# A change to a kernel

A Trainium2 kernel in Tile. Each change is traced through the code before it is run; then its result is given, and at the end why.

## The inputs

From the reference program:

~~~python
kernel_name = 'mk_adj_resnorm_d2_adj_512_c99611'
def setup_inputs(seed: int = 0):
    np.random.seed(seed)
    _w = jnp.asarray
    def _rec_inputs():
        import jax
        import jax.numpy as jnp
        _gk = jax.random.key(seed)
        x = -0.0002928 + 1 * jax.random.normal(jax.random.fold_in(_gk, 1), (128, 128, 512), jnp.float32)
        _a = jax.random.bernoulli(jax.random.fold_in(_gk, 2), 0.125, (128, 128, 128))
        adj = _a
        return x, adj
    x, adj = _rec_inputs()
    def _L0_gnn_setup():
        import jax, jax.numpy as jnp
        import numpy as np
        QUERY_DIM = 512
        HEADS = 4
        DIM_HEAD = 64
        INNER = HEADS * DIM_HEAD
        B, N = (4, 2048)
        key = jax.random.key(seed)
        ks = jax.random.split(key, 6)
        s = 1.0 / np.sqrt(QUERY_DIM)
        x = jax.random.normal(ks[0], (B, N, QUERY_DIM), dtype=jnp.float32)
        adjacency_mask = jax.random.randint(ks[1], (B, N, N), 0, 2) > 0
        Wq = jax.random.normal(ks[2], (QUERY_DIM, INNER), dtype=jnp.float32) * s
        Wk = jax.random.normal(ks[3], (QUERY_DIM, INNER), dtype=jnp.float32) * s
        Wv = jax.random.normal(ks[4], (QUERY_DIM, INNER), dtype=jnp.float32) * s
        Wo = jax.random.normal(ks[5], (INNER, QUERY_DIM), dtype=jnp.float32) * (1.0 / np.sqrt(INNER))
        bo = jnp.zeros((QUERY_DIM,), dtype=jnp.float32)
        return {'x': x, 'adjacency_mask': adjacency_mask, 'Wq': Wq, 'Wk': Wk, 'Wv': Wv, 'Wo': Wo, 'bo': bo}
    _L0_gnn_all = _L0_gnn_setup()
    _L0_gnn_in = {k: v for k, v in _L0_gnn_all.items() if k in ('Wq', 'Wk', 'Wv', 'Wo', 'bo', )}
    del _L0_gnn_all
    def _L1_gnn_setup():
        import jax, jax.numpy as jnp
        import numpy as np
        EMB = 512
        HEADS = 8
        HEAD_DIM = 64
        INNER = HEADS * HEAD_DIM
        B, S = (2, 2048)
        SCALE = HEAD_DIM ** (-0.5)
        MIN_SCORE = -1000000000.0
        LN_EPS = 1e-05
        key = jax.random.key(seed)
        ks = jax.random.split(key, 6)
        x = jax.random.normal(ks[0], (B, S, EMB), dtype=jnp.float32)
        graph_mask = jax.random.uniform(ks[1], (B, S, S)) < 0.05
        gamma = jnp.ones((EMB,), jnp.float32)
        beta = jnp.zeros((EMB,), jnp.float32)
        w_qkv = jax.random.normal(ks[2], (3 * INNER, EMB), jnp.float32) * EMB ** (-0.5)
        w_out = jax.random.normal(ks[3], (EMB, INNER), jnp.float32) * INNER ** (-0.5)
        b_out = jnp.zeros((EMB,), jnp.float32)
        return {'x': x, 'graph_mask': graph_mask, 'gamma': gamma, 'beta': beta, 'w_qkv': w_qkv, 'w_out': w_out, 'b_out': b_out}
    _L1_gnn_all = _L1_gnn_setup()
    _L1_gnn_in = {k: v for k, v in _L1_gnn_all.items() if k in ('gamma', 'beta', 'w_qkv', 'w_out', 'b_out', )}
    del _L1_gnn_all
    return {
        "x": x,
        "adj": adj,
        "L0_gnn_Wq": _L0_gnn_in["Wq"],
        "L0_gnn_Wk": _L0_gnn_in["Wk"],
        "L0_gnn_Wv": _L0_gnn_in["Wv"],
        "L0_gnn_Wo": _L0_gnn_in["Wo"],
        "L0_gnn_bo": _L0_gnn_in["bo"],
        "L1_gnn_gamma": _L1_gnn_in["gamma"],
        "L1_gnn_beta": _L1_gnn_in["beta"],
        "L1_gnn_w_qkv": _L1_gnn_in["w_qkv"],
        "L1_gnn_w_out": _L1_gnn_in["w_out"],
        "L1_gnn_b_out": _L1_gnn_in["b_out"],
    }
~~~

## The kernel

This version passes the check below.

~~~python
from contextlib import ExitStack
import numpy as np
import concourse.bass as bass
import concourse.tile as tile
from concourse import mybir
from concourse._compat import with_exitstack
from concourse.masks import make_identity
F32 = mybir.dt.float32
U8 = mybir.dt.uint8
AF = mybir.ActivationFunctionType
ALU = mybir.AluOpType
AX = mybir.AxisListType
PSUM = bass.MemoryType.PSUM
P = 128
D = 64
G = 2
EPS = 1e-5
NEG0 = -float(np.finfo(np.float32).max)
NEG1 = -1e9
SCALE = D ** -0.5
@with_exitstack
def kernel_body(ctx: ExitStack, tc: tile.TileContext, x, adj, wq, wk, wv, wo, bo,
                            gamma, beta, w_qkv, w_out, b_out, out):
    nc = tc.nc
    B, N, E = x.shape
    KC = E // P
    NG = B // G
    T = G * N
    INNER = (wq.shape[1], w_out.shape[1])
    HEADS = (INNER[0] // D, INNER[1] // D)
    const = ctx.enter_context(tc.tile_pool(name="const", bufs=1))
    one = ctx.enter_context(tc.tile_pool(name="one", bufs=1))
    two = ctx.enter_context(tc.tile_pool(name="two", bufs=2))
    three = ctx.enter_context(tc.tile_pool(name="three", bufs=3))
    six = ctx.enter_context(tc.tile_pool(name="six", bufs=6))
    dram = ctx.enter_context(tc.tile_pool(name="dram", bufs=2, space=bass.MemoryType.DRAM))
    ps_mm = ctx.enter_context(tc.tile_pool(name="ps_mm", bufs=4, space=PSUM))
    ps_st = ctx.enter_context(tc.tile_pool(name="ps_st", bufs=1, space=PSUM))
    ctx.enter_context(tc.manual_schedule())
    def mm_tile(name):
        return ps_mm.tile([P, 512], F32, tag="mm", name=name)
    later, latest = [], []
    def flush(what=later):
        while what:
            what.pop(0)()
    R, M = {}, {}
    spare = []
    def spare_rows(pool, tag, n):
        rows_n = pool.tile([P, n, E], F32, tag=tag, name=f"raw_{tag}_{len(spare)}")
        spare.extend(rows_n[:, i] for i in range(n))
    for i in range(4):
        spare_rows(six, "r", 2)
    for tag, n in (("qk1", 4), ("v1", 2), ("xT1", 2)):
        spare_rows(one, tag, n)
    def load(g):
        if g >= NG:
            return
        R[g] = six.tile([P, G, E], F32, tag="r", name=f"r_{g}")
        M[g] = six.tile([P, G, N], U8, tag="m", name=f"m_{g}")
        nc.sync.dma_start(R[g], x[g * G:(g + 1) * G].rearrange("b n e -> n b e"))
        nc.sync.dma_start(M[g], adj[g * G:(g + 1) * G].rearrange("b i j -> i b j"))
    R[0] = six.tile([P, G, E], F32, tag="r", name="r_0")
    M[0] = six.tile([P, G, N], U8, tag="m", name="m_0")
    for b in range(G):
        nc.sync.dma_start(R[0][:, b], x[b])
    ident = const.tile([P, P], F32, name="ident")
    make_identity(nc, ident)
    eye = const.tile([P, P], U8, name="eye")
    nc.vector.tensor_copy(eye, ident)
    mhalf = const.tile([P, 4], F32, name="mhalf")
    nc.gpsimd.memset(mhalf, -0.5)
    HF = INNER[0] // 2
    w0 = const.tile([P, KC, 2, 3, HF], F32, name="w0")
    ws0 = const.tile([P, 3, KC // 2, 3, HF], F32, name="ws0")
    for h in range(2):
        for i, w in enumerate((wq, wk, wv)):
            nc.sync.dma_start(w0[:, :, h, i, :], w[:, h * HF:(h + 1) * HF].rearrange("(c p) f -> p c f", p=P))
    nc.sync.dma_start(M[0], adj[:G].rearrange("b i j -> i b j"))
    load(1)
    wo0 = const.tile([P, INNER[0] // P, E], F32, name="wo0")
    nc.sync.dma_start(wo0, wo.rearrange("(c p) f -> p c f", p=P))
    bias0 = const.tile([P, E], F32, name="bias0")
    nc.sync.dma_start(bias0, bo[None, :].to_broadcast([P, E]))
    bias1 = const.tile([P, E], F32, name="bias1")
    w1 = const.tile([P, KC, 3 * INNER[1]], F32, name="w1")
    wo1 = const.tile([P, INNER[1] // P, E], F32, name="wo1")
    gb_raw = const.tile([2 * KC, P], F32, name="gb_raw")
    gb = const.tile([P, 2 * KC], F32, name="gb")
    setup = []
    def load_transposed(dst, src, name, scaled=0):
        rows, cols = src.shape
        raws = []
        for r in range(rows // P):
            raw = spare.pop(0)
            nc.sync.dma_start(raw, src[r * P:(r + 1) * P, :])
            raws.append(raw)
        def part(r):
            raw = raws[r]
            pt = mm_tile(f"{name}t_{r}")
            for c in range(cols // P):
                nc.tensor.transpose(pt[:, c * P:(c + 1) * P], raw[:, c * P:(c + 1) * P], ident)
            to = dst[:, :, r * P:(r + 1) * P]
            pt = pt.rearrange("p (c f) -> p c f", f=P)
            if r * P < scaled:
                nc.scalar.activation(to, pt, AF.Copy, scale=SCALE)
            elif r % 2:
                nc.scalar.copy(to, pt)
            else:
                nc.vector.tensor_copy(to, pt)
        setup.extend(lambda r=r: part(r) for r in range(rows // P))
    nc.sync.dma_start(gb_raw[:KC], gamma.rearrange("(c p) -> c p", p=P))
    nc.sync.dma_start(gb_raw[KC:], beta.rearrange("(c p) -> c p", p=P))
    def turn_gamma_beta():
        pt = mm_tile("gb_t")
        nc.tensor.transpose(pt[:, :2 * KC], gb_raw, ident[:2 * KC, :2 * KC])
        nc.vector.tensor_copy(gb, pt[:, :2 * KC])
    I1 = INNER[1]
    KH = KC // 2
    w1qk = w1[:, :, :2 * I1].rearrange("p c (t h f) -> p c t h f", t=2, h=2)
    w1v = w1[:, :, 2 * I1:].rearrange("p c (h f) -> p c h f", h=2)
    wsqk = const.tile([P, 3, KH, 2, I1 // 2], F32, name="wsqk")
    wsv = const.tile([P, 3, KH, I1 // 2], F32, name="wsv")
    def combine(eng, *sets):
        for n in range(4):
            for b11, b12, b21, b22, t2, t3, t4 in sets:
                o, a, b = ((b12, b12, b11), (t2, b22, b12), (t3, t2, b11), (t4, b21, t2))[n]
                eng.tensor_tensor(o, a, b, op=ALU.subtract)
    def weight_sums(w, ws):
        sets = []
        for c in range(KH):
            if w is w1qk:
                quarters = [w[:, d, :, h] for d in (c, KH + c) for h in range(2)]
            else:
                quarters = [w[:, d, h] for d in (c, KH + c) for h in range(2)]
            sets.append((*quarters, *(ws[:, i, c] for i in range(3))))
        combine(nc.vector, *sets)
    def weight_sums_0(eng, lo, hi):
        combine(eng, tuple(t.rearrange("p c t f -> p c (t f)") for t in (
            *(w0[:, c:c + KH, h, lo:hi] for c in (0, KH) for h in range(2)),
            *(ws0[:, i, :, lo:hi] for i in range(3)))))
    WSO = tuple(const.tile([P, 3, i // P // 2, E // 2], F32, name=f"wso{l}") for l, i in enumerate(INNER))
    def weight_sums_out(l):
        hk = INNER[l] // P // 2
        w = (wo0, wo1)[l]
        combine(nc.vector, (*(w[:, c:c + hk, h * E // 2:(h + 1) * E // 2] for c in (0, hk) for h in range(2)),
                            *(WSO[l][:, i] for i in range(3))))
    load_transposed(w1, w_qkv, "w_qkv", scaled=INNER[1])
    setup.append(turn_gamma_beta)
    load_transposed(wo1, w_out, "w_out")
    setup.append(setup.pop(-3))
    nc.sync.dma_start(bias1, b_out[None, :].to_broadcast([P, E]))
    WO = (wo0, wo1)
    RATIO, XT, QK, V, QKV = {}, {}, {}, {}, {}
    def put(t, name):
        scr = dram.tile(list(t.shape), F32, tag=name.split("_")[0], name=name)
        nc.sync.dma_start(scr, t)
        return scr
    def fetch(dst, scr):
        src = scr.rearrange("(a r) q x -> r q a x", r=32)
        for q in range(4):
            nc.sync.dma_start(dst[32 * q:32 * q + 32], src[:, q])
    SCR, RAW = {}, {}
    def turn(l, g):
        if not 0 <= g < NG:
            return
        t = one.tile([P, 4, G * KC * 32], F32, tag="turned", bufs=2, name=f"turned{l}_{g}")
        for b in range(G):
            nc.vector.transpose(t.rearrange("p a (b c i) -> p a b c i", b=G, c=KC)[:, :, b],
                                R[g][:, b].rearrange("p (c a i) -> p a c i", a=4, i=32))
        SCR[l] = put(t, f"scr{l}_{g}")
    def arrive(l, g):
        if not 0 <= g < NG:
            return
        RAW[l] = one.tile([P, 4, G, KC, 32], F32, tag="raw", name=f"raw{l}_{g}")
        fetch(RAW[l].rearrange("p a b c i -> p a (b c i)"), SCR[l])
    def transposed(g):
        xT = XT[0, g] = one.tile([P, KC, T], F32, tag="xT0", name=f"xT0_{g}")
        for b in range(G):
            pt = mm_tile(f"xt{g}_{b}")
            for c in range(KC):
                nc.tensor.transpose(pt[:, c * N:(c + 1) * N], R[g][:, b, c * P:(c + 1) * P], ident)
            (nc.scalar.copy, nc.vector.tensor_copy)[b](xT[:, :, b * N:(b + 1) * N],
                                                       pt.rearrange("p (c n) -> p c n", c=KC))
        if g > 0:
            sums(0, g)
    def in_order(g):
        if not 0 <= g < NG:
            return
        xT = XT[0, g] = one.tile([P, KC, T], F32, tag="xT0", name=f"xT0_{g}")
        for b in range(G):
            nc.scalar.copy(xT[:, :, b * N:(b + 1) * N].rearrange("p c (a j) -> p a c j", a=4),
                           RAW[0][:, :, b])
    def finish(g, half):
        if not 0 <= g < NG:
            return
        raw = RAW[1]
        if half == 0:
            XT[1, g] = one.tile([P, KC, T], F32, tag="xT1", name=f"xT1_{g}")
        xT = XT[1, g]
        for c in range(half * KH, (half + 1) * KH):
            nc.scalar.activation(xT[:, c, :].rearrange("p (b a j) -> p b a j", b=G, a=4),
                                 raw[:, :, :, c, :].rearrange("p a b j -> p b a j"),
                                 AF.Identity, bias=gb[:, KC + c:KC + c + 1], scale=gb[:, c:c + 1])
        if half == 1:
            sums(1, g)
    def finish_direct(g):
        xT = XT[1, g] = one.tile([P, KC, T], F32, tag="xT1", name=f"xT1_{g}")
        for b in range(G):
            pt = mm_tile(f"ht{g}_{b}")
            for c in range(KC):
                nc.tensor.transpose(pt[:, c * N:(c + 1) * N], R[g][:, b, c * P:(c + 1) * P], ident)
            for c in range(KC):
                o, i = xT[:, c, b * N:(b + 1) * N], pt[:, c * N:(c + 1) * N]
                scale, bias = gb[:, c:c + 1], gb[:, KC + c:KC + c + 1]
                if b == 0:
                    nc.scalar.activation(o, i, AF.Identity, bias=bias, scale=scale)
                else:
                    nc.vector.tensor_scalar(o, i, scale, bias, op0=ALU.mult, op1=ALU.add)
        sums(1, g)
    def sums(l, g):
        if not 0 <= g < NG:
            return
        xs = XS[l, g] = one.tile([P, 4, KH, N], F32, tag=f"xs{l}", name=f"xs{l}_{g}")
        halves_sums(xs, XT[l, g].rearrange("p (h c) (b n) -> p b h c n", h=2, b=2))
    def halves_sums(xs, a):
        s1, s2, s3, s4 = (xs[:, i] for i in range(4))
        for o, a0, a1, op in ((s1, a[:, 1, 0], a[:, 1, 1], ALU.add),
                              (s2, s1, a[:, 0, 0], ALU.subtract),
                              (s4, a[:, 0, 1], s2, ALU.subtract),
                              (s3, a[:, 0, 0], a[:, 1, 0], ALU.subtract)):
            nc.gpsimd.tensor_tensor(o, a0, a1, op=op)
    XS, ACC, EV = {}, {}, {}
    INTO = {1: ("a", True), 2: ("c", True), 6: ("a", False), 5: ("f", True), 7: ("a", False),
            4: ("a", False), 3: ("f", False)}
    def product(kind, g, i):
        if not 0 <= g < NG:
            return
        xT = XT[1, g].rearrange("p (h c) (b n) -> p b h c n", h=2, b=2)
        xs = XS[1, g]
        left = {1: xT[:, 0, 0], 2: xT[:, 0, 1], 3: xs[:, 3], 4: xT[:, 1, 1], 5: xs[:, 0],
                6: xs[:, 1], 7: xs[:, 2]}[i]
        w, ws = (w1qk, wsqk) if kind == "qk" else (w1v, wsv)
        def right(c):
            return {1: lambda: w[:, c, :, 0] if kind == "qk" else w[:, c, 0],
                    2: lambda: w[:, KH + c, :, 0] if kind == "qk" else w[:, KH + c, 0],
                    3: lambda: w[:, KH + c, :, 1] if kind == "qk" else w[:, KH + c, 1],
                    4: lambda: ws[:, 2, c], 5: lambda: w[:, c, :, 1] if kind == "qk" else w[:, c, 1],
                    6: lambda: ws[:, 0, c], 7: lambda: ws[:, 1, c]}[i]()
        which, first = INTO[i]
        if first and which == "c":
            ACC[kind, which] = mm_tile(f"{kind}{which}_{g}")
        elif first:
            ACC[kind, which] = ps_st.tile([P, 512], F32, tag=which, name=f"{kind}{which}_{g}")
        acc = ACC[kind, which]
        if kind == "qk":
            todo = [(acc[:, (t * 2 + j) * P:(t * 2 + j + 1) * P], right(c)[:, t, j * P:(j + 1) * P],
                     left[:, c], c) for t in range(2) for j in range(2) for c in range(KH)]
        else:
            todo = [(acc[:, :I1 // 2], left[:, c], right(c), c) for c in range(KH)]
        for n, (o, lhsT, rhs, c) in enumerate(todo):
            nc.tensor.matmul(o, lhsT, rhs, start=first and n == 0, stop=n == len(todo) - 1,
                             skip_group_check=True)
        taken(kind, g, i, acc)
    def taken(kind, g, i, acc):
        if i == 1:
            if kind == "qk":
                QK[1, g] = one.tile([P, 2 * I1 // P, T], F32, tag="qk1", name=f"qk1_{g}")
            else:
                V[1, g] = one.tile([P, G, I1], F32, tag="v1", name=f"v1_{g}")
        n = 512 if kind == "qk" else I1 // 2
        src = acc[:, :n]
        def whole(b, h):
            if kind == "qk":
                return QK[1, g].rearrange("p (t h j) n -> p t h j n", t=2, h=2)[:, :, h, :, b * N:(b + 1) * N]
            return V[1, g][:, b, h * n:(h + 1) * n]
        def like(ap, b, h):
            return ap.rearrange("p (t j n) -> p t j n", t=2, j=2) if kind == "qk" else ap
        if i in (1, 5, 6):
            e = one.tile([P, 512], F32, tag=f"e{i}", name=f"e{kind}{i}_{g}")[:, :n]
            EV[kind, i] = e
            nc.scalar.copy(e, src)
        elif i == 4:
            nc.scalar.copy(whole(1, 0), like(src, 1, 0))
        elif i in (2, 3, 7):
            b, h, e = {2: (0, 0, 1), 3: (0, 1, 6), 7: (1, 1, 5)}[i]
            nc.vector.tensor_add(whole(b, h), like(src, b, h), like(EV[kind, e], b, h))
    def product_0(g, *which):
        if not 0 <= g < NG:
            return
        xT = XT[0, g].rearrange("p (h c) (b n) -> p b h c n", h=2, b=2)
        xs = XS[0, g]
        for i in which:
            left = {1: xT[:, 0, 0], 2: xT[:, 0, 1], 3: xs[:, 3], 4: xT[:, 1, 1], 5: xs[:, 0],
                    6: xs[:, 1], 7: xs[:, 2]}[i]
            right = {1: w0[:, :KH, 0], 2: w0[:, KH:, 0], 3: w0[:, KH:, 1], 4: ws0[:, 2],
                     5: w0[:, :KH, 1], 6: ws0[:, 0], 7: ws0[:, 1]}[i]
            bank, first = INTO[i]
            if i == 1:
                QKV[g] = two.tile([P, G, 2, 3, P], F32, tag="qkv0", name=f"qkv0_{g}")
            if first and bank == "c":
                ACC[0, bank] = mm_tile(f"c0_{g}")
            elif first:
                ACC[0, bank] = ps_st.tile([P, 512], F32, tag=f"{bank}0", name=f"{bank}0_{g}")
            acc = ACC[0, bank]
            todo = [(t, c) for t in range(3) for c in range(KH)]
            for n, (t, c) in enumerate(todo):
                lhsT, rhs = (right[:, c, t], left[:, c]) if t < 2 else (left[:, c], right[:, c, t])
                nc.tensor.matmul(acc[:, t * P:(t + 1) * P], lhsT, rhs, start=first and n == 0,
                                 stop=n == len(todo) - 1, skip_group_check=True)
            src = acc[:, :3 * P]
            def whole(b, h):
                return QKV[g][:, b, h].rearrange("p t n -> p (t n)")
            if i in (1, 5, 6):
                EV[0, i] = one.tile([P, 512], F32, tag=f"e{i}", name=f"e0_{i}_{g}")[:, :3 * P]
                nc.scalar.copy(EV[0, i], src)
            elif i == 4:
                nc.scalar.copy(whole(1, 0), src)
            else:
                b, h, e = {2: (0, 0, 1), 3: (0, 1, 6), 7: (1, 1, 5)}[i]
                nc.vector.tensor_add(whole(b, h), src, EV[0, e])
    def plain_0(*what):
        xT = XT[0, 0]
        for kind, i in what:
            acc = mm_tile(f"plain_{kind}{i}")[:, :2 * P]
            for c in range(KC):
                lhsT, rhs = ((xT[:, c, i * N:(i + 1) * N], w0[:, c, :, 2]) if kind == 2 else
                             (w0[:, c, i, kind], xT[:, c]))
                nc.tensor.matmul(acc, lhsT, rhs, start=c == 0, stop=c == KC - 1)
            acc = acc.rearrange("p (x n) -> p x n", x=2)
            if kind == 0:
                nc.scalar.activation(QKV[0][:, :, i, 0], acc, AF.Copy, scale=SCALE)
            elif kind == 1:
                nc.vector.tensor_copy(QKV[0][:, :, i, 1], acc)
            else:
                nc.scalar.copy(QKV[0][:, i, :, 2], acc)
    def out_product(l, g, *which):
        if not 0 <= g < NG:
            return
        aT = AT[l, g]
        hk = INNER[l] // P // 2
        w, ws = WO[l], WSO[l]
        EH = E // 2
        for i in which:
            sums_at = {3: 3, 5: 0, 6: 1, 7: 2}
            left = (SO[l, g][:, sums_at[i]] if i in sums_at else
                    {1: aT[:, 0, :hk], 2: aT[:, 0, hk:], 4: aT[:, 1, hk:]}[i])
            right = {1: w[:, :hk, :EH], 2: w[:, hk:, :EH], 3: w[:, hk:, EH:], 4: ws[:, 2],
                     5: w[:, :hk, EH:], 6: ws[:, 0], 7: ws[:, 1]}[i]
            bank, first = INTO[i]
            if first and bank == "c":
                ACC["o", bank] = mm_tile(f"oc{l}_{g}")
            elif first:
                ACC["o", bank] = ps_st.tile([P, 512], F32, tag=(bank, f"{bank}0")[l == 1 or g >= NG - 2],
                                          name=f"o{bank}{l}_{g}")
            acc = ACC["o", bank][:, :EH]
            for c in range(hk):
                nc.tensor.matmul(acc, left[:, c], right[:, c], start=first and c == 0, stop=c == hk - 1,
                                 skip_group_check=True)
            b, h = {1: (0, 0), 2: (0, 0), 6: (0, 1), 3: (0, 1), 5: (1, 1), 7: (1, 1), 4: (1, 0)}[i]
            part = R[g][:, b, h * EH:(h + 1) * EH]
            nc.vector.tensor_add(part, acc, part)
    SM, TOTAL, NMAX, PT, AT, SO = {}, {}, {}, {}, {}, {}
    K0, K1 = HEADS[0] // 2, HEADS[1] // 2
    PARTS = (0, 1, 2)
    def group_of(s, part):
        g = s - (3 if part else 1)
        return g if 0 <= g < NG else None
    def scores(s):
        made = {}
        for part in PARTS:
            g = group_of(s, part)
            if g is None:
                continue
            if part == 1:
                ps = [ps_st.tile([P, 512], F32, tag=t, name=f"sc{part}_{g}_{t}") for t in ("a0", "f0")]
            else:
                ps = [mm_tile(f"sc{part}_{g}_{i}") for i in range(2)]
            ps = [x.rearrange("p (k n) -> p k n", n=N) for x in ps]
            if part == 0:
                for b in range(G):
                    for h in range(HEADS[0]):
                        r = slice((h % 2) * D, (h % 2 + 1) * D)
                        q_, k_ = (QKV[g][r, b, h // 2, i, :] for i in range(2))
                        nc.tensor.matmul(ps[h % 2][:, b * K0 + h // 2, :], q_, k_, start=True, stop=True)
            else:
                t = slice((part - 1) * N, part * N)
                for h in range(HEADS[1]):
                    r = slice((h % 2) * D, (h % 2 + 1) * D)
                    q_, k_ = (QK[1, g][r, i * K1 + h // 2, t] for i in range(2))
                    nc.tensor.matmul(ps[h % 2][:, h // 2, :], q_, k_, start=True, stop=True)
            made[part] = ps
        return made
    def with_self(g):
        if 0 <= g < NG:
            nc.vector.tensor_tensor(M[g], M[g], eye[:, None, :].to_broadcast([P, G, N]), op=ALU.max)
    def cleared(s, *parts):
        for part in parts:
            if group_of(s, part) is not None:
                sm = SM[part] = one.tile([P, 2, K1, N], F32, tag=f"sm{part}", name=f"sm{part}_{s}")
                nc.gpsimd.memset(sm, NEG1 if part else NEG0)
    def masked(made, s, *parts):
        for part in parts:
            g = group_of(s, part)
            if g is None:
                continue
            for i in range(2):
                if part == 0:
                    mask = M[g][:, :, None, :].to_broadcast([P, G, K0, N])
                    o, sc = (x.rearrange("p (b k) n -> p b k n", b=G) for x in (SM[0][:, i], made[0][i]))
                else:
                    mask = M[g][:, part - 1, None, :].to_broadcast([P, K1, N])
                    o, sc = SM[part][:, i], made[part][i]
                nc.vector.copy_predicated(o, mask, sc)
    def maxima(s, *parts):
        for part in parts:
            if group_of(s, part) is not None:
                NMAX[part] = one.tile([P, 2, K1], F32, tag=f"nmax{part}", name=f"nmax{part}_{s}")
                nc.vector.tensor_reduce(NMAX[part], SM[part], AX.X, ALU.max, negate=True)
                TOTAL[part] = one.tile([P, 2, K1], F32, tag=f"total{part}", name=f"total{part}_{s}")
    def exps(s, part, *halves):
        if group_of(s, part) is None:
            return
        sm, nmax, total = SM[part], NMAX[part], TOTAL[part]
        for i in halves:
            for k in range(K1):
                nc.scalar.activation(sm[:, i, k, :], sm[:, i, k, :], AF.Exp, bias=nmax[:, i, k:k + 1],
                                     accum_out=total[:, i, k:k + 1])
    def normalised(s, *parts):
        for part in parts:
            if group_of(s, part) is None:
                continue
            rec = one.tile([P, 2, K1], F32, tag=f"rec{part}", name=f"rec{part}_{s}")
            nc.vector.reciprocal(rec, TOTAL[part])
            nc.gpsimd.tensor_tensor(SM[part], SM[part], rec[:, :, :, None].to_broadcast([P, 2, K1, N]),
                                    op=ALU.mult)
    def turned_tile(s, part):
        pT = PT[group_of(s, part), part] = one.tile([P, 4, 2 * K1, 32], F32, tag=f"pT{part}",
                                                    name=f"pT{part}_{s}")
        return pT
    def blocks(s, *parts):
        for part in parts:
            if group_of(s, part) is not None:
                t = one.tile([P, 4, 2 * K1 * 32], F32, tag="turned", bufs=2, name=f"turnedp{part}_{s}")
                nc.vector.transpose(t.rearrange("p q (h r) -> p q h r", r=32),
                                    SM.pop(part).rearrange("p i k (q r) -> p q (i k) r", r=32))
                SCR["p", part] = put(t, f"scrp{part}_{s}")
    def probs_arrive(s, *parts):
        for part in parts:
            if group_of(s, part) is not None:
                fetch(turned_tile(s, part).rearrange("p a h i -> p a (h i)"), SCR.pop(("p", part)))
    def blocks_direct(s, *parts):
        for part in parts:
            if group_of(s, part) is None:
                continue
            sm, pT = SM.pop(part), turned_tile(s, part)
            for i in range(2):
                pt = mm_tile(f"pt{part}_{s}_{i}")
                for k in range(K1):
                    nc.tensor.transpose(pt[:, k * N:(k + 1) * N], sm[:, i, k, :], ident)
                (nc.scalar.copy, nc.vector.tensor_copy)[i](
                    pT[:, :, i * K1:(i + 1) * K1, :].rearrange("p a h r -> p h a r"),
                    pt.rearrange("p (h a r) -> p h a r", h=K1, a=4))
    def attend(s, *parts):
        for part in parts or PARTS:
            l = min(part, 1)
            g = s - (2, 4)[l]
            if not 0 <= g < NG:
                continue
            K = (K0, K1)[l]
            if part != 2:
                AT[l, g] = one.tile([P, G, K, N], F32, tag=f"aT{l}", name=f"aT{l}_{g}")
            pT = PT.pop((g, part))
            if part == 2:
                pm = mm_tile(f"av{part}_{g}")
            else:
                pm = ps_st.tile([P, 512], F32, tag="af"[part], name=f"av{part}_{g}")
            pm = pm.rearrange("p (k n) -> p k n", n=N)
            for b in range(G) if l == 0 else (part - 1,):
                for h in range(HEADS[l]):
                    i, kk = h % 2, h // 2
                    at = b * K0 + kk if l == 0 else kk
                    v = (QKV[g][:, b, kk, 2, i * D:(i + 1) * D] if l == 0
                         else V[1, g][:, b, h * D:(h + 1) * D])
                    nc.tensor.matmul(pm[i * D:(i + 1) * D, at, :].rearrange("p (a r) -> p a r", r=32), v,
                                     pT[:, :, i * K1 + at, :], start=True, stop=True)
            if l == 0:
                nc.scalar.copy(AT[l, g].rearrange("p b k n -> p (b k) n"), pm)
            else:
                nc.scalar.copy(AT[l, g][:, part - 1], pm)
    def out_sums(l, g):
        if not 0 <= g < NG:
            return
        K = HEADS[l] // 2
        so = SO[l, g] = one.tile([P, 4, K // 2, N], F32, tag=("so", "xs0")[l], name=f"so{l}_{g}")
        halves_sums(so, AT[l, g].rearrange("p b (h c) n -> p b h c n", h=2))
    def addend(l, g):
        if not 0 <= g < NG:
            return
        if l == 1:
            for b in range(G):
                nc.scalar.activation(R[g][:, b], R[g][:, b], AF.Copy, scale=RATIO[g][:, b:b + 1])
        nc.gpsimd.tensor_tensor(R[g], R[g], (bias0, bias1)[l][:, None, :].to_broadcast([P, G, E]),
                                op=ALU.add)
    MV = {}
    def stats(l, g, b):
        if not 0 <= g < NG:
            return
        if b == 0:
            MV[l, g] = two.tile([P, G, nc.vector.BN_AGGR_DIM], F32, tag="mv", name=f"mv{l}_{g}")
        st = three.tile([P, nc.vector.BN_STATS_DIM], F32, tag="st", name="st")
        nc.vector.bn_stats(st, R[g][:, b])
        nc.vector.bn_aggr(MV[l, g][:, b], st)
        if b == G - 1:
            roots(l, g)
    def power(l, g, var, n, plus, times=1.0):
        ve = two.tile([P, G], F32, tag=f"ve{n}", name=f"ve{l}{n}_{g}")
        nc.gpsimd.tensor_scalar(ve, var, times, plus, op0=ALU.mult, op1=ALU.add)
        root = two.tile([P, G], F32, tag=f"root{n}", name=f"root{l}{n}_{g}")
        nc.gpsimd.tensor_tensor(root, ve, mhalf[:, :G], op=ALU.pow)
        return ve, root
    def roots(l, g):
        mv = MV[l, g]
        if l == 0:
            ve1, root = power(l, g, mv[:, :, 1], 1, EPS * EPS, 1.0 + EPS)
        else:
            ve1, root = power(l, g, mv[:, :, 1], 1, EPS)
        shift = two.tile([P, G], F32, tag="shift", name=f"shift{l}_{g}")
        nc.gpsimd.tensor_tensor(shift, mv[:, :, 0], root, op=ALU.mult)
        nc.gpsimd.tensor_scalar_mul(shift, shift, -1.0)
        def ratios():
            ratio = RATIO[g] = three.tile([P, G], F32, tag="ratio", bufs=5, name=f"ratio_{g}")
            _, root0 = power(l, g, mv[:, :, 1], 0, EPS)
            nc.gpsimd.tensor_tensor(ratio, ve1, root, op=ALU.mult)
            nc.gpsimd.tensor_tensor(ratio, ratio, root0, op=ALU.mult)
        def norms():
            for b in range(G):
                nc.scalar.activation(R[g][:, b], R[g][:, b], AF.Identity, bias=shift[:, b:b + 1],
                                     scale=root[:, b:b + 1])
            if l == 1:
                nc.sync.dma_start(out[g * G:(g + 1) * G].rearrange("b n e -> n b e"), R[g])
        later.append(norms)
        if l == 0:
            latest.append(ratios)
    def whole_again():
        part = wo1[:, :K1 // 2, E // 2:]
        nc.vector.tensor_add(part, part, wo1[:, :K1 // 2, :E // 2])
    def out_plain(g, b, *steps):
        n = E // 2
        if 0 in steps:
            ACC["op", b] = ps_st.tile([P, 512], F32, tag=("a0", "f0")[b], name=f"op_{b}")
        acc = ACC["op", b]
        for i in steps:
            h = slice(i * n, (i + 1) * n)
            for c in range(K1):
                nc.tensor.matmul(acc[:, h], AT[1, g][:, b, c], wo1[:, c, h], start=i == 0 and c == 0,
                                 stop=c == K1 - 1, skip_group_check=True)
    def norm_plain(g, b):
        row = R[g][:, b]
        n = E // 2
        acc = ACC["op", b]
        st = two.tile([P, 2, nc.vector.BN_STATS_DIM], F32, tag="st_last", name=f"st_last{b}")
        for i in range(2):
            h = slice(i * n, (i + 1) * n)
            nc.vector.tensor_add(row[:, h], acc[:, h], row[:, h])
            nc.vector.bn_stats(st[:, i], row[:, h])
        mv = two.tile([P, nc.vector.BN_AGGR_DIM], F32, tag="mv", name=f"mv_last{b}")
        nc.vector.bn_aggr(mv, st)
        ve, root = (two.tile([P, 1], F32, tag=t, name=f"{t}_last{b}") for t in ("ve1", "root1"))
        nc.gpsimd.tensor_scalar(ve, mv[:, 1:2], 1.0, EPS, op0=ALU.mult, op1=ALU.add)
        nc.gpsimd.tensor_tensor(root, ve, mhalf[:, :1], op=ALU.pow)
        nc.vector.tensor_scalar(row, row, mv[:, 0:1], root, op0=ALU.subtract, op1=ALU.mult)
        nc.sync.dma_start(out[g * G + b], row)
    def v(g, *which):
        for i in which:
            product("v", g, i)
    def qk(g, *which):
        for i in which:
            product("qk", g, i)
    def prepare(n):
        for _ in range(min(n, len(setup))):
            setup.pop(0)()
    def opening():
        QKV[0] = two.tile([P, G, 2, 3, P], F32, tag="qkv0", name="qkv0_0")
        cleared(1, 0)
        transposed(0)
        plain_0((0, 0), (1, 0), (0, 1), (1, 1), (2, 0))
        for h in range(2):
            nc.scalar.activation(w0[:, :, h, 0, :], w0[:, :, h, 0, :], AF.Copy, scale=SCALE)
        weight_sums_0(nc.gpsimd, 0, 2)
        made = scores(1)
        plain_0((2, 1))
        masked(made, 1, 0)
        maxima(1, 0)
        transposed(1)
        weight_sums_0(nc.vector, 2, 3)
        exps(1, 0, 0)
        product_0(1, 1, 2)
        exps(1, 0, 1)
        prepare(2)
        load(2)
        normalised(1, 0)
        product_0(1, 6, 5)
        prepare(2)
        weight_sums_out(0)
        addend(0, 0)
        product_0(1, 7)
        blocks_direct(1, 0)
        cleared(2, 0)
        prepare(2)
        product_0(1, 3)
        prepare(4)
        product_0(1, 4)
        transposed(2)
    def step(s):
        direct = s in (2, 3)
        made = scores(s)
        load(s + 1)
        if s > 2:
            in_order(s)
            sums(0, s)
        masked(made, s, 0, 1, 2)
        attend(s)
        maxima(s, 0)
        if s > 3:
            maxima(s, 1)
        out_sums(0, s - 2)
        exps(s, 0, 0)
        product_0(s, 1)
        exps(s, 0, 1)
        out_product(0, s - 2, 1, 2, 5)
        if s == 3:
            maxima(s, 1)
        maxima(s, 2)
        product_0(s, 2)
        normalised(s, 0)
        out_product(0, s - 2, 6, 3)
        exps(s, 1, 0)
        stats(0, s - 2, 0)
        product_0(s, 6)
        exps(s, 1, 1)
        out_product(0, s - 2, 7)
        product_0(s, 5)
        out_product(0, s - 2, 4)
        stats(0, s - 2, 1)
        exps(s, 2, 0)
        product_0(s, 7)
        exps(s, 2, 1)
        normalised(s, 1)
        product_0(s, 3)
        blocks(s, 0)
        flush()
        product_0(s, 4)
        if direct:
            prepare(len(setup) - (s == 2))
        else:
            turn(1, s - 2)
        out_sums(1, s - 4)
        v(s - 3, 1, 2)
        out_product(1, s - 4, 1)
        if not direct:
            arrive(1, s - 2)
        blocks(s, 1)
        probs_arrive(s, 0)
        v(s - 3, 6, 5)
        out_product(1, s - 4, 2)
        normalised(s, 2)
        v(s - 3, 7, 3)
        turn(0, s + 1)
        v(s - 3, 4)
        flush(latest)
        cleared(s + 1, 0, 1)
        if direct:
            finish_direct(s - 2)
        else:
            finish(s - 2, 0)
        if s == 2:
            weight_sums(w1qk, wsqk)
            prepare(1)
        out_product(1, s - 4, 6, 5)
        if not direct:
            finish(s - 2, 1)
        out_product(1, s - 4, 7, 3, 4)
        blocks(s, 2)
        probs_arrive(s, 1)
        stats(1, s - 4, 0)
        stats(1, s - 4, 1)
        arrive(0, s + 1)
        probs_arrive(s, 2)
        cleared(s + 1, 2)
        addend(0, s - 1)
        with_self(s - 2)
        qk(s - 2, 1, 2, 6)
        flush()
        qk(s - 2, 5)
        addend(1, s - 3)
        qk(s - 2, 7, 3, 4)
        if s == 2:
            weight_sums(w1v, wsv)
        if s == 3:
            weight_sums_out(1)
    def closing(s):
        made = scores(s)
        masked(made, s, 0, 1, 2)
        attend(s)
        out_sums(0, s - 2)
        out_sums(1, s - 4)
        maxima(s, 0, 1)
        v(s - 3, 1, 2)
        exps(s, 0, 0)
        out_product(0, s - 2, 1)
        v(s - 3, 6)
        exps(s, 0, 1)
        out_product(0, s - 2, 2, 5)
        maxima(s, 2)
        v(s - 3, 5)
        exps(s, 1, 0)
        out_product(0, s - 2, 6, 3)
        normalised(s, 0)
        v(s - 3, 7)
        exps(s, 1, 1)
        out_product(0, s - 2, 7)
        stats(0, s - 2, 0)
        v(s - 3, 3)
        out_product(0, s - 2, 4)
        stats(0, s - 2, 1)
        v(s - 3, 4)
        out_product(1, s - 4, 1, 2)
        flush()
        exps(s, 2, 0)
        normalised(s, 1)
        blocks(s, 0)
        out_product(1, s - 4, 6, 5)
        finish_direct(s - 2)
        exps(s, 2, 1)
        flush(latest)
        out_product(1, s - 4, 7, 3, 4)
        blocks(s, 1)
        normalised(s, 2)
        probs_arrive(s, 0, 1)
        stats(1, s - 4, 0)
        stats(1, s - 4, 1)
        qk(s - 2, 1)
        cleared(s + 1, 0, 1)
        blocks(s, 2)
        probs_arrive(s, 2)
        cleared(s + 1, 2)
        addend(0, s - 1)
        addend(1, s - 3)
        with_self(s - 2)
        qk(s - 2, 2, 6)
        flush()
        qk(s - 2, 5, 7, 3, 4)
    def last():
        s = NG + 2
        made = scores(s)
        masked(made, s, 1)
        maxima(s, 1)
        attend(s)
        exps(s, 1, 0)
        masked(made, s, 2)
        maxima(s, 2)
        v(s - 3, 1)
        exps(s, 1, 1)
        out_product(1, s - 4, 1, 2)
        exps(s, 2, 0, 1)
        out_sums(1, s - 4)
        normalised(s, 1)
        v(s - 3, 2, 6)
        addend(1, s - 3)
        v(s - 3, 5)
        out_product(1, s - 4, 6, 5)
        whole_again()
        normalised(s, 2)
        v(s - 3, 7)
        blocks_direct(s, 1)
        v(s - 3, 3)
        out_product(1, s - 4, 7, 3)
        stats(1, s - 4, 0)
        out_product(1, s - 4, 4)
        v(s - 3, 4)
        attend(s + 1, 1)
        stats(1, s - 4, 1)
        blocks_direct(s, 2)
        flush()
        out_plain(NG - 1, 0, 0)
        attend(s + 1, 2)
        out_plain(NG - 1, 0, 1)
        norm_plain(NG - 1, 0)
        out_plain(NG - 1, 1, 0, 1)
        norm_plain(NG - 1, 1)
    opening()
    for s in range(2, NG):
        step(s)
    closing(NG)
    closing(NG + 1)
    last()
_INS = ['x', 'adj', 'L0_gnn_Wq', 'L0_gnn_Wk', 'L0_gnn_Wv', 'L0_gnn_Wo', 'L0_gnn_bo', 'L1_gnn_gamma',
        'L1_gnn_beta', 'L1_gnn_w_qkv', 'L1_gnn_w_out', 'L1_gnn_b_out']
_OUTS = [((128, 128, 512), 'float32')]
def kernel(**inputs):
    import numpy as _np
    import concourse.bacc as _bacc
    import concourse.tile as _tile
    from concourse import mybir as _mybir
    from concourse.bass_utils import run_bass_kernel_spmd as _run
    nc = _bacc.Bacc("TRN2", target_bir_lowering=False, num_devices=1)
    arrays, args = {}, []
    for name in _INS:
        a = _np.ascontiguousarray(inputs[name])
        arrays[f"in_{name}_dram"] = a
        args.append(nc.dram_tensor(f"in_{name}_dram", a.shape, _mybir.dt.from_np(a.dtype), kind="ExternalInput").ap())
    for i, (shape, dtype) in enumerate(_OUTS):
        dt = _mybir.dt.from_np(_np.dtype(dtype))
        args.append(nc.dram_tensor(f"out_{i}_dram", shape, dt, kind="ExternalOutput").ap())
    with _tile.TileContext(nc) as tc:
        kernel_body(tc, *args)
    r = _run(nc, [arrays], core_ids=[0])
    got = tuple(r.results[0][f"out_{i}_dram"] for i in range(len(_OUTS)))
    return got[0]
~~~

## The check

Each version is built for the chip and then run in the instruction-level simulator with its race detector on. The run must end, and the outputs must be finite and agree with the reference within bounds. A version can fail by a data race, a semaphore race, a deadlock, NaN or inf, wrong values, a read of memory that it has not written, or a refusal by the build. The simulator fills memory that was never written with NaN and refuses most reads of bytes that still belong to an earlier tile. Tile gives a tile its slot at its first write; tiles of one tag take their slots in the order in which the code first writes them, while other ready work may be reordered; a deadlock over slots is found when the kernel is built.

## Change 1, to the kernel above

~~~diff
--- before.py
+++ after.py
@@ -125,15 +125,15 @@
             for b11, b12, b21, b22, t2, t3, t4 in sets:
                 o, a, b = ((b12, b12, b11), (t2, b22, b12), (t3, t2, b11), (t4, b21, t2))[n]
                 eng.tensor_tensor(o, a, b, op=ALU.subtract)
-    def weight_sums(w, ws):
+    def weight_sums(eng, w, ws, *cs):
         sets = []
-        for c in range(KH):
+        for c in cs:
             if w is w1qk:
                 quarters = [w[:, d, :, h] for d in (c, KH + c) for h in range(2)]
             else:
                 quarters = [w[:, d, h] for d in (c, KH + c) for h in range(2)]
             sets.append((*quarters, *(ws[:, i, c] for i in range(3))))
-        combine(nc.vector, *sets)
+        combine(eng, *sets)
     def weight_sums_0(eng, lo, hi):
         combine(eng, tuple(t.rearrange("p c t f -> p c (t f)") for t in (
             *(w0[:, c:c + KH, h, lo:hi] for c in (0, KH) for h in range(2)),
@@ -608,7 +608,9 @@
         cleared(2, 0)
         prepare(2)
         product_0(1, 3)
-        prepare(4)
+        prepare(2)
+        weight_sums(nc.gpsimd, w1qk, wsqk, 0)
+        prepare(2)
         product_0(1, 4)
         transposed(2)
     def step(s):
@@ -627,11 +629,14 @@
         exps(s, 0, 0)
         product_0(s, 1)
         exps(s, 0, 1)
+        if s == 3:
+            product_0(s, 2)
         out_product(0, s - 2, 1, 2, 5)
         if s == 3:
             maxima(s, 1)
         maxima(s, 2)
-        product_0(s, 2)
+        if s != 3:
+            product_0(s, 2)
         normalised(s, 0)
         out_product(0, s - 2, 6, 3)
         exps(s, 1, 0)
@@ -674,7 +679,7 @@
         else:
             finish(s - 2, 0)
         if s == 2:
-            weight_sums(w1qk, wsqk)
+            weight_sums(nc.vector, w1qk, wsqk, 1)
             prepare(1)
         out_product(1, s - 4, 6, 5)
         if not direct:
@@ -695,7 +700,7 @@
         addend(1, s - 3)
         qk(s - 2, 7, 3, 4)
         if s == 2:
-            weight_sums(w1v, wsv)
+            weight_sums(nc.vector, w1v, wsv, 0, 1)
         if s == 3:
             weight_sums_out(1)
     def closing(s):
~~~

### Trace

1. Hunks in order.
 - Hunk 1: `weight_sums` takes an engine and a list of chunk indices `cs` in place of `range(KH)`. It touches `w1` and `wsqk`/`wsv`.
 - Hunk 2, in `opening`: `prepare(4)` becomes `prepare(2)`, `weight_sums(nc.gpsimd, w1qk, wsqk, 0)`, `prepare(2)`.
 - Hunk 3, in `step`: at s=3 `product_0(3, 2)` runs before `out_product(0, 1, 1, 2, 5)`. It touches tag "mm", `ACC[0,"c"]`, `EV[0,1]` and `QKV[3]`.
 - Hunk 4: the step 2 call does c=1 only, on Vector.
 - Hunk 5: the `w1v` call gets an engine and chunks 0, 1.

2. Signature and coverage. E=512, so KC=4 and KH=2. The old loop ran c=0 and 1 for both weights. The new calls give w1qk c=0 (opening) and c=1 (step 2), and w1v c=0, 1 (step 2). The printed code has no other caller, and each passes the engine first. `if w is w1qk` still compares with the same object, since both qk calls pass `w1qk` itself. Each chunk is processed exactly once. That matters because `(b12, b12, b11)` writes in place and a second run would subtract twice.

3. Are the w1 columns that chunk 0 reads written by then? `w1qk` covers columns 0..1023. `load_transposed(w1, ...)` has 1536/128=12 parts, and part r writes columns 128r..128r+127 of all four chunks, so parts 0..7 are needed. Setup order is parts 0..11, gamma/beta, then o0, o2, o3, o1 (the `pop(-3)` moves o1). In `opening`:
 - `prepare(2)` after `exps(1, 0, 1)`: parts 0, 1.
 - `prepare(2)` after `product_0(1, 6, 5)`: parts 2, 3.
 - `prepare(2)` after `cleared(2, 0)`: parts 4, 5.
 - the new `prepare(2)`: parts 6, 7.

 The new call stands right after part 7, so all 1024 columns are traced as written before it. Part 6 is a Vector copy and part 7 a Scalar copy. The reads on GpSimd are then cross-engine dependencies on tracked tiles, which Tile orders with semaphores. The count is exact, with no spare part.

4. Does any later part overwrite the modified columns? The second new `prepare(2)` runs parts 8 and 9, columns 1024..1279. Step 2 runs `prepare(len(setup) - 1)`: 7 remain, so 6 run (10, 11, gamma/beta, o0, o2, o3), and then `prepare(1)` runs o1. None touches columns below 1024. The total is still 10 in the opening, so the tail order is as before.

5. Does anything read the original b12 of chunk 0 between the opening and step 2's call? Apart from `weight_sums` itself, readers of `w1qk` are `product("qk", ...)` only, through `right(c)`. In the opening no `qk` is called. In step 2 `v(-1, ...)` returns on `if not 0 <= g < NG`, and `qk(0, 1, 2, 6)` comes after `weight_sums(nc.vector, w1qk, wsqk, 1)`. Both chunks of `wsqk` are thus written before the first read `ws[:, 0, c]` in `qk(0, 6)`.

6. Arithmetic of chunk 0 alone. Quarters are d=0, h=0/1 and d=2, h=0/1, so b11, b12, b21, b22. The steps are b12-=b11, t2=b22-b12, t3=t2-b11, t4=b21-t2. Chunk 1 uses d=1 and 3. The sets share no bytes, so splitting them changes no value. Interleaving by n only matters inside a set. Each step after the first reads an earlier one's output on the same 128 partitions with the same core ownership, and Tile tracks the edges. The Trainium skill's page on GPSIMD warns of a core reading partitions that another core wrote; here every core reads only its own partitions.

7. Operand legality on GpSimd. All operands are SBUF fp32: `w1qk[:, 0, :, 1]` is [128, 2, 256] with steps 512 and 1, and `wsqk[:, i, 0]` is [128, 2, 256] contiguous. No PSUM is involved. ALU.subtract on `gpsimd.tensor_tensor` is already issued by `halves_sums`, and its operands there are fp32 as well. `wsqk` has its own const slot, so an earlier first write displaces nothing.

8. Can GpSimd's new place form a cycle? Its predecessor in `opening` is the memset of `cleared(2, 0)`, which waits for the old sm0 to be released by the transposes of `blocks_direct(1, 0)`; those are earlier on PE. The new ops wait for part 6 and 7 copies. Those need PE transposes and mm slots freed by Vector and Scalar copies. Before them, `product_0(1, 3)` needs `xs[:, 3]`, written by `sums(0, 1)` in `transposed(1)`, well ahead. Next on GpSimd is `sums(0, 2)` in `transposed(2)`. Its tile xs0 waits for matmuls of `product_0(1, 3)` and `product_0(1, 7)`, earlier on PE. `product_0(1, 4)` reads `ws0[:, 2]`, already written by `weight_sums_0`. Every wait points backwards.

9. The same for step 2: `weight_sums(nc.vector, ..., 1)` now has four Vector ops. Its inputs are long written, and the GpSimd writes of chunk 0 are disjoint from it. If the tracker joins them, the edge only points back to the opening.

10. Hunk 3 at s=3: does `product_0(3, 2)` have its inputs? `left = xT[:, 0, 1]` comes from `in_order(3)` and `w0[:, KH:, 0]` from the start. `EV[0, 1]` is written by `product_0(3, 1)`, still directly before apart from exps. `QKV[3]` is created at i=1; its first write is the `tensor_add` at i=2. Tag qkv0 has two slots. QKV[2] was read by `scores(3)` and stays live; QKV[1]'s last reader is `attend(3)` part 0 with g=3-2=1, which precedes. So the slot frees without anything issued later.

11. PSUM in that stretch. `scores(3)` takes four mm tiles (parts 0 and 2, since group_of(3, 2)=0) and a0, f0 for part 1. `masked(made, 3, 0, 1, 2)` reads all before either order. `c0_3` now takes an mm slot before `oc0_1`; each is drained by the Vector add in its own call. At most two new mm tiles are live against four slots. `out_product` at g=1 uses tags "a" and "f", while `product_0(3, 1)` holds "a0" with its group kept open for i=6. Those are different banks. `c0_3` has start at n==0 in a bank that no open group shares, so no has_written bit of another group is cleared.

12. Name clash: `ACC[0, "c"]` against `ACC["o", "c"]`, separate keys. `EV[0, 1]` sits in tag e1, next rewritten by `v(0, 1)` much later; the reader has only moved earlier. For s≠3 the branch `if s != 3` keeps the old place, so product 2 runs once each trip: s=2 late, s=3 early, s=127 late. Products 6, 5, 7, 3, 4 are unmoved.

13. Vector order at s=3: the QKV add waits on PE's `c0_3`, whose inputs do not depend on the later `maxima(3, 1)` or the out adds. The `out_product` i=5 matmul needs `SO[0, 1]` from GpSimd `out_sums`, issued before. No loop arises.

14. Hunk 5: chunks 0, 1 of w1v on Vector are identical to before, ahead of `v(0, ...)` in step 3, with parts 8..11 done in step 2.

15. Weighing. No fault was found. The riskiest new access is GpSimd's read and in-place write of w1 chunk 0 before setup ends. It is closed by the first new `prepare(2)`, which brings the count to eight parts, exactly the 1024 q and k columns. The forecast is that the version passes.

Verdict before the run: it passes the check (chance of passing: 95 in 100).

### Result

The version passed the check. It also gave the right result on a Trainium2 chip.

## Why change 1 passed

A near version read memory that it had not written, or went out of bounds:

~~~text
RuntimeError: Attempt to read data for sbuf tensor w1_118 (id: 25) accessed memory that's partially uninitialized
~~~

From that version to this one:

~~~diff
--- before.py
+++ after.py
@@ -608,7 +608,8 @@
         cleared(2, 0)
         prepare(2)
+        product_0(1, 3)
+        prepare(2)
         weight_sums(nc.gpsimd, w1qk, wsqk, 0)
-        product_0(1, 3)
-        prepare(4)
+        prepare(2)
         product_0(1, 4)
         transposed(2)
~~~

The early GpSimd sums could most easily have read `w1` before its columns existed. `w1qk` spans columns 0 to 1023, and each `w_qkv` part fills 128 of them, so eight parts must precede `weight_sums(nc.gpsimd, w1qk, wsqk, 0)`. The passing order calls `prepare(2)` four times before it: parts 0 to 7, exactly 1024 columns.

The near version made the same call after three `prepare(2)` calls, when only columns 0 to 767 were written. The chunk 0 quarters with h=1 are columns 256 to 511 and 768 to 1023, so the very first subtract, `b12` minus `b11`, reads 256 unwritten columns. The message names `w1_118` as "partially uninitialized"; it does not name the instruction, so this subtract is the likely one. The differing lines put `product_0(1, 3)` and another `prepare(2)` ahead of the sums.

The deciding rule comes from the code and the message: Tile orders a read after writes already traced, and it cannot order it after writes that the code issues later. Parts 8 and 9, now after the sums, write columns 1024 to 1279 only. Both `w1qk` chunks and `wsqk` are finished before `qk(0, 1, 2, 6)` and `qk(0, 5)` read them; `qk(0, 6)` is the first to read `wsqk`, and `qk(0, 5)` the first to read the rewritten quarter of `w1qk`.

The trace in hindsight. Step 3 decided it, with the eight-part count and "no spare part".

- Step 12, "s=127 late": NG = 128/2 = 64 and the loop is `range(2, NG)`, so the last step is s=63.
- Step 14, "parts 8..11 done in step 2": parts 8 and 9 run in `opening`, 10 and 11 in step 2, as step 4 has it.
- Step 10, "`w0[:, KH:, 0]` from the start": its query columns are rewritten in `opening` by the `scale=SCALE` activation, still long before s=3.

None changes the verdict. The run settles the slot and PSUM doubts of steps 8 to 11 for the simulator, and the chip run gave the right result.

To carry over. When a computation on a loaded tile is moved into the middle of a queued setup, count the setup parts run before it and compare the columns they fill with the columns its views read, the strided halves included.
